# A change to a kernel

A Trainium2 kernel in Tile for eight cores. Each change is traced through the code before it is run; then its result is given, and at the end why.

## The inputs

From the reference program:

~~~python
kernel_name = 'mk_seq_postln_d1_jaxref_r4_203509'
~~~

The reference program's inputs, by name, type and shape, before any split over the cores:

~~~text
L0_attn_x: bfloat16 [2, 2048, 256]
L0_attn_WQ: bfloat16 [256, 256]
L0_attn_bQ: bfloat16 [256]
L0_attn_WK: bfloat16 [256, 256]
L0_attn_bK: bfloat16 [256]
L0_attn_WV: bfloat16 [256, 256]
L0_attn_bV: bfloat16 [256]
L0_attn_WO: bfloat16 [256, 256]
L0_attn_bO: bfloat16 [256]
L0_attn_rel_pos_table: bfloat16 [1023, 16]
L0_ffn_Wr: bfloat16 [48, 256]
L0_ffn_W1: bfloat16 [48, 4, 256, 256]
L0_ffn_b1: bfloat16 [48, 4, 256]
L0_ffn_W2: bfloat16 [48, 4, 256, 64]
L0_ffn_b2: bfloat16 [48, 4, 64]
~~~

## The kernel

This version passes the check below. Parts that the changes do not touch are left out, as marked.

~~~python
import ml_dtypes
import numpy as np
import concourse.bass as bass
import concourse.tile as tile
from concourse import mybir
AF = mybir.ActivationFunctionType
OP = mybir.AluOpType
AX = mybir.AxisListType
F32 = mybir.dt.float32
# ... lines 10 to 18 stand in the diff
    ident = np.eye(128, dtype=np.float32)
    perm = np.zeros((128, 128), np.float32)
    key = np.zeros(128, np.int64)
    for s in range(4):
        for m in range(32):
            key[32 * s + m] = 4 * (31 - m) + s
            perm[key[32 * s + m], 32 * s + m] = 1.0
    c = np.arange(4)[:, None, None]
    t = np.arange(128)
    mask_n = np.where(4 * t[None, :, None] + c >= key[None, None, :], 0.0, NEG).astype(np.float32)
    mask_t = np.where(4 * t[None, None, :32] + c >= key[None, :, None], 0.0, NEG).astype(np.float32)
# ... lines 30 to 55 stand in the diff
    mv = work.tile([128, 2], F32, name="mv", tag="mv", bufs=2)
    nc.vector.bn_aggr(mv[:], bs[:])
    rstd = work.tile([128, 1], F32, name="rstd", tag="rstd", bufs=2)
    nc.gpsimd.tensor_scalar(out=rstd[:], in0=mv[:, 1:2], scalar1=1e-5, scalar2=None, op0=OP.add)
    nc.gpsimd.tensor_tensor(out=rstd[:], in0=rstd[:], in1=mhalf[:, 0:1], op=OP.pow)
    nc.vector.tensor_scalar(out=out, in0=ps[:], scalar1=mv[:, 0:1], scalar2=rstd[:], op0=OP.subtract, op1=OP.mult)
class Counted:
    def __init__(self, engine):
        self.engine, self.cols = engine, 0.0
    def _count(self, out, weights):
        n = 1
        for d in out.shape[1:]:
            n *= d
        self.cols += n * weights.shape[0] * out.shape[0] / 16384
    def matmul(self, out, lhsT, rhs, **kw):
        self._count(out, lhsT)
        self.engine.matmul(out, lhsT, rhs, **kw)
    def transpose(self, out, in_, ident):
        self._count(out, in_)
        self.engine.transpose(out, in_, ident)
def attention(tc, ins, pools, st):
    nc = tc.nc
    T = Counted(nc.tensor)
    sb, work, psS, psO, psM, dram = pools
    pid_s = nc.sync.partition_id() % 4
    x = ins["L0_attn_x"]
    ca, cb = _consts()
    cat = nc.inline_tensor(ca.astype(ml_dtypes.bfloat16), "consts_a")
    cbt = nc.inline_tensor(cb.astype(ml_dtypes.bfloat16), "consts_b")
    cA = sb.tile([128, 385], BF, name="cA")
    cM = sb.tile([128, 160], BF, name="cM")
    warm = sb.tile([128, 512], BF, name="warm")
    nc.vector.memset(warm[:], 0.0)
    wact = sb.tile([128, 1], F32, name="wact")
    nc.scalar.activation(wact[:], warm[:, 0:1], AF.Exp)
# ... lines 91 to 107 left out
    nc.gpsimd.memset(VA[:, :, :, 16:32], 1.0)
    nc.sync.dma_start(out=cA[:], in_=cat[:, :])
    ident, perm, negI = cA[:, 0:128], cA[:, 128:256], cA[:, 256:384]
    ind = cA[:, 384:385]
    st["ident"] = ident
    wn = {}
    xn = [sb.tile([128, 4, 256], BF, name=f"xn{i}") for i in range(4)]
    xq = sb.tile([128, 4, 256], BF, name="xq")
    st["xq"] = xq
    tab = sb.tile([128, 4, 16], BF, name="tab")
    def ldw(nm):
        wn[nm] = sb.tile([128, 2, 256], BF, name=f"wn{nm}")
        nc.sync.dma_start(out=wn[nm][:], in_=ins["L0_attn_" + nm].rearrange("(a p) i -> p a i", p=128))
    def ldx(i):
        nc.sync.dma_start(out=xn[i][:], in_=x[0, 512 * i:512 * i + 512, :].rearrange("(k p) d -> p k d", p=128))
    ldw("WK")
    ldx(0)
    ldw("WQ")
    nc.sync.dma_start(
        out=xq[:], in_=x[0].rearrange("(n t c) d -> c t n d", t=128, c=4)[bass.ds(pid_s, 1)].squeeze(0))
    nc.sync.dma_start(out=tab[:], in_=ins["L0_attn_rel_pos_table"][511:1023, :].rearrange("(i p) h -> p i h", p=128))
    brow = sb.tile([1, 2, 512], BF, name="brow")
    nc.vector.memset(brow[:], 0.0)
    for j, nm in enumerate(("bK", "bQ")):
        nc.sync.dma_start(out=brow[:, j, :].rearrange("p (h e) -> p h e", e=32)[:, :, 0:16],
                          in_=ins["L0_attn_" + nm].rearrange("(h d) -> h d", d=16).unsqueeze(0))
    nc.sync.dma_start(out=cM[:], in_=cbt[bass.ds(pid_s, 1), :, :].squeeze(0))
    mask_n, mask_t = cM[:, 0:128], cM[:, 128:160]
    ldw("WV")
    for i in range(1, 4):
        ldx(i)
    ldw("WO")
    XT = sb.tile([128, 2, 2048], BF, name="XT")
    XQT = sb.tile([128, 2, 512], BF, name="XQT")
    vcopy = lambda o, i: nc.vector.tensor_copy(out=o, in_=i)
    acopy = lambda o, i: nc.scalar.copy(out=o, in_=i)
    OB = psO.tile([128, 512], F32, name="ob")
    def junk(n, lo=0, hi=512):
        for _ in range(n):
            T.matmul(OB[:, lo:hi], warm[:, 0:128], warm[:, lo:hi], start=hi - lo == 512, stop=True, skip_group_check=True)
    def wtrans(nm, dst, eng):
        pt = psM.tile([128, 2, 2, 128], BF, name="pt", tag="m")
        for it in range(2):
            for ot in range(2):
                T.transpose(pt[:, it, ot, :], wn[nm][:, ot, 128 * it:128 * it + 128], ident)
        if nm in ("WK", "WQ"):
            for it in range(2):
                o = dst[:, it, :].rearrange("p (h e) -> p h e", e=32)[:, :, 0:16]
                i = pt[:, it].rearrange("p o (h e) -> p (o h) e", e=16)
                eng(o, i)
        else:
            eng(dst[:], pt[:].rearrange("p i o e -> p i (o e)"))
    bkc = sb.tile([128, 4], F32, name="bkc")
    bqc = sb.tile([128, 4], F32, name="bqc")
    def bias_cols():
        pt = psM.tile([128, 8], F32, name="ptb", tag="m")
        for j in range(2):
            for g in range(4):
                T.matmul(pt[:, 4 * j + g:4 * j + g + 1], brow[:, j, 128 * g:128 * g + 128], ident[0:1, 0:1], start=True, stop=True)
        indf = sb.tile([128, 1], F32, name="indf")
        nc.vector.tensor_copy(out=indf[:], in_=ind)
        nc.vector.tensor_scalar(out=bkc[:], in0=pt[:, 0:4], scalar1=indf[:], scalar2=None, op0=OP.add)
        nc.vector.tensor_scalar(out=bqc[:], in0=pt[:, 4:8], scalar1=0.25, scalar2=None, op0=OP.mult)
    def xthalf(src, dst, i, pm, dt, eng):
        pt = psM.tile([128, 4, 128], BF, name="ptx", tag="m")
        for k in range(4):
            T.transpose(pt[:, k, :], src[:, k, 128 * dt:128 * dt + 128], pm)
        eng(dst[:, dt, 512 * i:512 * i + 512], pt[:].rearrange("p n e -> p (n e)"))
    def xtrans(src, dst, i, pm):
        for dt in range(2):
            xthalf(src, dst, i, pm, dt, (vcopy, acopy)[dt])
    KT, QA = {}, {}
    KTA = sb.tile([128, 4, 2048], BF, name="KTA")
    st["reuse"] = (KTA[:].rearrange("p g k -> p (g k)"), VA[:].rearrange("p k h e -> p (k h e)"))
    kdone = [0] * 4
    def kproj(g, j):
# ... lines 184 to 186 left out
        nc.vector.tensor_scalar(out=KT[g][:, 512 * j:512 * j + 512], in0=ps[:], scalar1=bkc[:, g:g + 1], scalar2=None, op0=OP.add)
        kdone[g] = j + 1
    def prep(g):
        ks, mp = KS[g % 2], MP[g % 2]
        mpv = mp[:].rearrange("p n (h e) -> p n h e", e=32)[:, :, :, 16]
        KT[g] = KTA[:, g, :]
        kproj(g, 0)
        for h in range(4):
            cp = (nc.gpsimd.tensor_copy, nc.vector.tensor_copy)[g == 0 and h % 2]
            cp(out=ks[32 * h:32 * h + 32, h, :], in_=KT[g][32 * h:32 * h + 32, 0:128])
        yield
        ps = psM.tile([128, 512], F32, name="psq", tag="m")
        for dt in range(2):
            T.matmul(ps[:], WQ[:, dt, 128 * g:128 * g + 128], XQT[:, dt, :], start=dt == 0, stop=dt == 1)
        qt = work.tile([128, 512], BF, name="qt", tag="qt", bufs=2)
        if g == 0:
            nc.scalar.activation(qt[:], ps[:], AF.Identity, bias=bqc[:, g:g + 1], scale=0.25)
        else:
            nc.vector.tensor_scalar(out=qt[:], in0=ps[:], scalar1=0.25, scalar2=bqc[:, g:g + 1], op0=OP.mult, op1=OP.add)
        yield
        if g > 1:
            kproj(g, 1)
            yield
        ps = psM.tile([128, 4, 128], F32, name="psn", tag="m")
        T.matmul(ps[:], qt[:, 0:128], ks[:], start=True, stop=False)
        T.matmul(ps[:], ident, mask_n.unsqueeze(1).broadcast_to([128, 4, 128]), start=False, stop=True)
        nc.vector.tensor_reduce(out=mpv[:, 0], in_=ps[:], op=OP.max, axis=AX.X)
        ps = psM.tile([128, 3, 4, 32], F32, name="psn2", tag="m")
        for n in range(1, 4):
            T.matmul(ps[:, n - 1], qt[:, 128 * n:128 * n + 128], ks[:, :, 0:32], start=True, stop=True)
        nc.vector.tensor_reduce(out=mpv[:, 1:4], in_=ps[:], op=OP.max, axis=AX.X)
        yield
        if g > 1:
            kproj(g, 2)
            yield
        ps = psM.tile([128, 512], F32, name="psp", tag="m")
        for n in range(4):
            T.matmul(ps[:, 128 * n:128 * n + 128], mp[:, n, :], negI, start=True, stop=True)
        qa = sb.tile([128, 512], BF, name=f"qa{g}")
        nc.vector.scalar_tensor_tensor(out=qa[:], in0=ps[:], scalar=0.25, in1=qt[:], op0=OP.mult, op1=OP.add)
        QA[g] = qa
        yield
        if g > 1:
            kproj(g, 3)
            yield
    vdone = [0]
    def vproj(k2, eng):
        ps = psM.tile([128, 2, 256], F32, name="psv", tag="m")
        for k in range(2):
            kb = 2 * k2 + k
            for dt in range(2):
                T.matmul(ps[:, k, :], XT[:, dt, 128 * kb:128 * kb + 128], WV[:, dt, :], start=dt == 0, stop=dt == 1)
        eng(VA[:, 2 * k2:2 * k2 + 2, :, 0:16], ps[:].rearrange("p k (h d) -> p k h d", d=16))
        vdone[0] = 2 * k2 + 2
    EB = sb.tile([128, 16, 160], BF, name="EB")
    def strips():
        pt = psM.tile([16, 4, 128], BF, name="ptt", tag="m")
        for i in range(4):
            T.transpose(pt[:, i, :], tab[:, i, :], ident)
        nb = sb.tile([16, 1], F32, name="nb")
        nc.vector.tensor_scalar(out=nb[:], in0=pt[:, 3, 127:128], scalar1=-1.0, scalar2=None, op0=OP.mult)
        ext = sb.tile([16, 512], BF, name="ext")
        nc.scalar.activation(ext[:], pt[:].rearrange("p i e -> p (i e)"), AF.Exp, bias=nb[:])
        CK["ext"] = ext
        strip_load(ext, 0.0, 1.0, EB)
    def strip_load(ext, masked, far, dst):
        if far == 0.0:
            nc.vector.memset(Fp[:, :, 0:34], masked)
            nc.vector.memset(Fp[:, :, 158:192], far)
        for r in range(7):
            lo = 33 if r < 3 else 32
            hi = 32 + (514 - r) // 4
            d0 = 4 * (lo - 32) + r - 3
            n = hi - lo + 1
            (nc.vector if r % 2 else nc.gpsimd).tensor_copy(out=Fp[:, r, lo:hi + 1], in_=ext[:, bass.ds(d0, n, step=4)])
        Fd = dram.tile([16, 7, 192], BF, name="Fd" if far else "Fd2")
        nc.sync.dma_start(out=Fd[:], in_=Fp[:])
        for s in range(4):
            b = Fd[:, bass.ds(pid_s + (3 - s), 1), 1:161]
            src = bass.AP(b.tensor, b.offset, [[1, 32], [7 * 192, 16], [1, 160]])
            nc.sync.dma_start(out=dst[32 * s:32 * s + 32, :, :], in_=src)
    RS = sb.tile([128, 4, 16], F32, name="RS")
    st["RS"] = RS
    ON = {}
# ... lines 271 to 299 stand in the diff
                n = min(b - 32 * kb, 160) - q0
                if n > 0:
                    nc.vector.tensor_tensor(out=p[:, :, off:off + n], in0=p[:, :, off:off + n],
                                            in1=EB[:, 4 * g:4 * g + 4, q0:q0 + n], op=OP.mult)
        def av():
            if i == 0:
                OT[ci, g] = OB[:, lo:hi]
            o = OT[ci, g]
# ... lines 308 to 315 stand in the diff
        nt = W // 128
        n0 = lo // 128
        ot = work.tile([128, W], BF, name="ot", tag="ot", bufs=2)
        vcopy(ot[:], OT[ci, g])
        yield
        pt = psM.tile([128, nt, 4, 32], BF, name="pto", tag="m")
        for n in range(nt):
            T.transpose(pt[:, n].rearrange("p h e -> p (h e)"), ot[:, 128 * n:128 * n + 128], ident)
        rs = RS[:, n0:n0 + nt, 4 * g:4 * g + 4]
        nc.vector.reciprocal(out=rs, in_=pt[:, :, :, 16])
        if ci not in ON:
            ON[ci] = sb.tile([128, nt, 256], BF, name=f"on{ci}")
        nc.vector.tensor_tensor(
            out=ON[ci][:, :, 64 * g:64 * g + 64].rearrange("p n (h d) -> p n h d", d=16),
            in0=pt[:, :, :, 0:16], in1=rs.unsqueeze(3).broadcast_to([128, nt, 4, 16]), op=OP.mult)
        yield
    ones1 = sb.tile([1, 128], BF, name="ones1")
    nc.vector.memset(ones1[:], 1.0)
    rrow = sb.tile([1, 256], BF, name="rrow")
    def orow():
        wtrans("WO", WO, vcopy)
        bv = sb.tile([128, 2], BF, name="bv")
        nc.gpsimd.dma_start(out=bv[:], in_=ins["L0_attn_bV"].rearrange("(a p) -> p a", p=128))
        bo = sb.tile([1, 256], BF, name="bo")
        nc.gpsimd.dma_start(out=bo[:], in_=ins["L0_attn_bO"][:].unsqueeze(0))
        yield
        ps = psM.tile([1, 256], F32, name="psr", tag="m")
        for dt in range(2):
            T.matmul(ps[:], bv[:, dt:dt + 1], WO[:, dt, :], start=dt == 0, stop=dt == 1)
        nc.vector.tensor_tensor(out=rrow[:], in0=ps[:], in1=bo[:], op=OP.add)
        yield
    X1 = sb.tile([128, 4, 256], BF, name="X1")
    st["X1"] = X1
# ... lines 349 to 351 left out
    def finish(ci):
        lo, hi = CHUNKS[ci]
        n0, nt = lo // 128, (hi - lo) // 128
        onT, lg = {}, {}
        def fa(n):
            pt = psM.tile([128, 2, 128], BF, name="ptf", tag="m")
            for dt in range(2):
                T.transpose(pt[:, dt, :], ON[ci][:, n, 128 * dt:128 * dt + 128], ident)
            onT[n] = work.tile([128, 2, 128], BF, name="onT", tag="onT", bufs=2)
            vcopy(onT[n][:], pt[:])
        def fb(n):
            ps = psM.tile([128, 256], F32, name="psy", tag="m")
            T.matmul(ps[:], ident, xq[:, n0 + n, :], start=True, stop=False)
# ... lines 365 to 367 left out
            layernorm(nc, work, mhalf, ps, X1[:, n0 + n, :])
# ... lines 369 to 386 left out
        nc.vector.tensor_scalar(out=c[:], in0=rs, scalar1=1e-30, scalar2=1e25, op0=OP.max, op1=OP.min)
        nc.vector.tensor_tensor(out=c[:], in0=c[:], in1=rs, op=OP.is_equal)
        nc.vector.tensor_reduce(out=ok[:, k:k + 1], in_=c[:], op=OP.add, axis=AX.XY)
    def flag_early():
        nc.vector.memset(ok[:], 512.0)
        jk = sb.tile([16, 512], BF, name="jk")
        nc.vector.tensor_scalar(out=jk[:], in0=CK["ext"][:], scalar1=1e-17, scalar2=1e17, op0=OP.max, op1=OP.min)
        nc.vector.tensor_tensor(out=jk[:], in0=jk[:], in1=CK["ext"][:], op=OP.is_equal)
        nc.vector.tensor_reduce(out=ok[0:16, 2:3], in_=jk[:], op=OP.add, axis=AX.X)
        yield
        rs_check(0, 3, 0)
        nc.vector.tensor_tensor(out=ok[:, 2:3], in0=ok[:, 2:3], in1=ok[:, 0:1], op=OP.add)
        yield
    def flag():
        rs_check(3, 4, 1)
        okb = sb.tile([128, 1], BF, name="okb")
        nc.vector.tensor_tensor(out=okb[:], in0=ok[:, 1:2], in1=ok[:, 2:3], op=OP.add)
        ps = psM.tile([1, 1], F32, name="psf", tag="m")
        T.matmul(ps[:], okb[:], st["C"][:, 256:257], start=True, stop=True)
        fl = sb.tile([1, 1], U32, name="fl")
        nc.vector.tensor_scalar(out=fl[:], in0=ps[:], scalar1=73727.5, scalar2=None, op0=OP.is_lt)
        st["flag"] = fl
    def exact():
        V, T = nc.vector, nc.tensor
        identf = st["CF"][:, 1006:1134]
        LB = EB
        pt = psM.tile([16, 4, 128], BF, name="xt0", tag="m")
        for i in range(4):
            T.transpose(pt[:, i, :], tab[:, i, :], ident)
        nb = sb.tile([16, 1], F32, name="xnb")
        V.tensor_scalar(out=nb[:], in0=pt[:, 3, 127:128], scalar1=-1.0, scalar2=None, op0=OP.mult)
        ext = sb.tile([16, 512], BF, name="xext")
        V.tensor_scalar(out=ext[:], in0=pt[:].rearrange("p i e -> p (i e)"), scalar1=nb[:], scalar2=None, op0=OP.add)
# ... lines 420 to 428 stand in the diff
                T.matmul(ps[:], WQ[:, dt, bass.ds(g * 128, 128)], XQT[:, dt, :], start=dt == 0, stop=dt == 1)
            qt = work.tile([128, 512], BF, name="xqt", tag="qt", bufs=2)
            V.tensor_scalar(out=qt[:], in0=ps[:], scalar1=0.25, scalar2=bqc[:, bass.ds(g, 1)], op0=OP.mult, op1=OP.add)
            def biased(q, pr, kb):
                w = 512 - 32 * kb
                n = min(w, 160)
                s = psS.tile([128, 2, 512], F32, name="xs", tag="s")
                for j in range(2):
                    h = 2 * pr + j
                    T.matmul(s[:, j, 0:w], ktg[32 * h:32 * h + 32, 128 * kb:128 * kb + 128],
                             q[32 * h:32 * h + 32, 32 * kb:512], start=True, stop=True, tile_position=(32 * h, 0))
# ... lines 440 to 446 stand in the diff
                        V.tensor_copy(out=mx[:], in_=s[:])
                    else:
                        V.tensor_tensor(out=mx[:, :, 512 - w:512], in0=mx[:, :, 512 - w:512], in1=s[:, :, 0:w], op=OP.max)
                for j in range(2):
                    pm = psM.tile([128, 4, 128], F32, name="xpm", tag="m")
                    for n in range(4):
                        T.transpose(pm[:, n, :], mx[:, j, 128 * n:128 * n + 128], identf)
                    V.tensor_reduce(out=mp[:, :, 32 * (2 * pr + j) + 16], in_=pm[:], op=OP.max, axis=AX.X)
            ps = psM.tile([128, 512], F32, name="xpp", tag="m")
            for n in range(4):
                T.matmul(ps[:, 128 * n:128 * n + 128], mp[:, n, :], negI, start=True, stop=True)
            qa = work.tile([128, 512], BF, name="xqa", tag="qt", bufs=2)
            V.scalar_tensor_tensor(out=qa[:], in0=ps[:], scalar=0.25, in1=qt[:], op0=OP.mult, op1=OP.add)
# ... lines 460 to 466 stand in the diff
                        T.matmul(OB[32 * h:32 * h + 32, 512 - w:512], vag[:, kb, h, :], e[:, j, 0:w],
                                 start=kb == 0, stop=True, tile_position=(0, 32 * h), skip_group_check=True)
            ot = work.tile([128, 512], BF, name="xot", tag="qt", bufs=2)
            V.tensor_copy(out=ot[:], in_=OB[:])
            pt = psM.tile([128, 4, 4, 32], BF, name="xpt", tag="m")
            for n in range(4):
                T.transpose(pt[:, n].rearrange("p h e -> p (h e)"), ot[:, 128 * n:128 * n + 128], ident)
            rs = work.tile([128, 4, 4], F32, name="xrs", tag="xrs", bufs=2)
            V.reciprocal(out=rs[:], in_=pt[:, :, :, 16])
            for ci, n0, nt in ((0, 0, 3), (1, 3, 1)):
                V.tensor_tensor(out=ON[ci][:, :, bass.ds(g * 64, 64)].rearrange("p n (h d) -> p n h d", d=16),
                                in0=pt[:, n0:n0 + nt, :, 0:16], in1=rs[:, n0:n0 + nt].unsqueeze(3).broadcast_to([128, nt, 4, 16]), op=OP.mult)
        for ci in range(2):
            for _ in finish(ci):
                pass
    st["flag_fn"], st["exact"] = flag, exact
    MS = {mybir.EngineType.PE, mybir.EngineType.Activation, mybir.EngineType.DVE}
    def streams():
        p1 = prep(1)
        X = lambda j, dt: (lambda: xthalf(xn[j], XT, j, perm, dt, (vcopy, acopy)[dt]))
        Vp = lambda k: (lambda: vproj(k, (acopy, vcopy)[k % 4 == 1]))
        Kp = lambda g, j: (lambda: kproj(g, j))
        P1 = lambda: next(p1)
        for f in (X(1, 0), X(1, 1), Vp(0), Kp(0, 1), P1, Vp(1), P1, X(2, 0), X(2, 1), Vp(2), P1, Kp(0, 2), Vp(3), P1,
                  X(3, 0), X(3, 1), Vp(4), Kp(0, 3), Kp(1, 1), Vp(5), Kp(1, 2), Vp(6), Kp(1, 3), Vp(7)):
            f()
            yield
# ... lines 494 to 502 stand in the diff
    st.update(OB=OB, junk=junk)
    fills = []
    pend = []
    def pump(k):
        done = 0
        while done < k and fills:
            try:
                next(fills[0])
                done += 1
            except StopIteration:
                fills.pop(0)
        return done
    def closed(d):
        if d[3]:
            e = oepi(d[4], d[5])
            next(e)
            fills.insert(0, e)
            if d[4] == 0 and d[5] == 3:
# ... lines 521 to 527 stand in the diff
        xtrans(xn[0], XT, 0, perm)
        wtrans("WQ", WQ, acopy)
        junk(1)
        bias_cols()
        p0 = prep(0)
        next(p0)
        xtrans(xq, XQT, 0, ident)
        junk(2)
        next(p0)
        strips()
        junk(2)
        next(p0)
        wtrans("WV", WV, acopy)
        junk(3)
        next(p0)
        junk(2)
        fills.append(streams())
# ... lines 545 to 552 stand in the diff
                    fills.append(st["moe_prep"]())
                    st["first_exchange"]()
# ... lines 555 to 582 stand in the diff
            if d is not pend[-1]:
                closed(d)
        pump(100)
        for _ in oepi(1, 3):
            pass
        for _ in finish(1):
            pass
G8 = [list(range(8))]
NIT = 5
def _consts2():
    p = np.arange(128)
    c = np.zeros((128, 128 + 128 + 128), np.float32)
    c[:, 0:128] = p[:, None] < p[None, :]
    c[:, 128:256] = p[:, None] <= p[None, :]
    c[:, 256:384] = 1.0
    f = np.zeros((128, 768 + 32 + 192 + 4 + 8 + 2 + 128 + 128 + 6 + 4), np.float32)
    f[:, 0:768] = np.tile(p, 6)[None, :]
    f[:, 768:800] = 32.0 - np.arange(32)[None, :]
    f[:, 800:992] = (np.arange(192) % 32 != 0)[None, :]
    f[:, 992:994] = [1, 2]
    f[:, 994:996] = [-3, -4]
    f[:, 996:1001] = 5.0 ** -np.arange(1, 6)[None, :] * 1.00001
    f[:, 1004] = p
    f[:, 1005] = p + 1
    f[:, 1006:1134] = np.eye(128)
    f[:, 1134:1262] = (p[:, None] % 6) == (p[None, :] % 6)
    f[0:6, 1262:1268] = np.eye(6)
    f[:, 1268:1272] = np.array([-127.5, -127.5, 3841.5, 3841.5])[None, :] / 128
    return c, f
def moe_load(tc, ins, pools, st):
    nc = tc.nc
    sb, work, psS, psO, psM, dram = pools
    ca, cf = _consts2()
    cat = nc.inline_tensor(ca.astype(ml_dtypes.bfloat16), "consts_c")
# ... lines 617 to 635 left out
    st.update(W1=W1, W2=W2, b1n=b1n, b2b=b2b, wrn=wrn)
# ... lines 637 to 641 left out
    for i in range(1):
# ... lines 643 to 645 left out
        st["acc"].append(acc)
# ... lines 647 to 649 left out
def moe_prep(tc, pools, st):
    nc = tc.nc
    sb, work, psS, psO, psM, dram = pools
    ident = st["ident"]
    pt = psM.tile([128, 2, 48], BF, name="ptw", tag="m")
    for dt in range(2):
        nc.tensor.transpose(pt[:, dt, :], st["wrn"][:, 128 * dt:128 * dt + 128], ident[0:48, 0:48])
# ... lines 657 to 661 left out
    nc.tensor.transpose(pt[:], st["b1n"][:], ident[0:48, 0:48])
# ... lines 663 to 666 left out
def logits(tc, pools, st, n):
    nc = tc.nc
    sb, work, psS, psO, psM, dram = pools
    X1, ident = st["X1"], st["ident"]
    pt = psM.tile([128, 2, 128], BF, name="ptl", tag="m")
    for dt in range(2):
        nc.tensor.transpose(pt[:, dt, :], X1[:, n, 128 * dt:128 * dt + 128], ident)
    xt = work.tile([128, 2, 128], BF, name="xt", tag="xt", bufs=2)
# ... lines 675 to 699 left out
def moe(tc, ins, outs, pools, st):
    nc = tc.nc
    sb, work, psS, psO, psM, dram = pools
# ... lines 703 to 708 left out
    ident, table, LR = st["ident"], st["table"], st["LR"]
    V, A, P, T = nc.vector, nc.scalar, nc.gpsimd, nc.tensor
# ... lines 711 to 717 left out
    mx = sb.tile([96, 8], F32, name="mx")
    V.max(mx[:], pt[:])
    m3 = sb.tile([96, 3], F32, name="m3")
    V.tensor_copy(out=m3[:, 0:2], in_=mx[:, 0:8:7])
    V.tensor_scalar(out=m3[:, 2:3], in0=mx[:, 7:8], scalar1=-1.0, scalar2=None, op0=OP.mult)
# ... lines 723 to 742 left out
    lo = sb.tile([96, 1], F32, name="lo")
    V.scalar_tensor_tensor(out=lo[:], in0=wd[:], scalar=-1e-6, in1=bb[0:96, 2:3], op0=OP.mult, op1=OP.subtract)
# ... lines 745 to 748 left out
    for it in range(NIT):
        stp = steps[:, it:it + 1]
        nth = work.tile([96, 2], F32, name="nth", tag="nth", bufs=2)
        V.tensor_scalar(out=nth[:], in0=kn, scalar1=stp, scalar2=lo[:], op0=OP.mult, op1=OP.subtract)
        th = work.tile([96, 2], F32, name="th", tag="th", bufs=2)
        V.tensor_scalar(out=th[:], in0=kp, scalar1=stp, scalar2=lo[:], op0=OP.mult, op1=OP.add)
        cn = work.tile([96, 4], F32, name="cn", tag="cn", bufs=2)
        ps = psM.tile([96, 4], F32, name="psc", tag="m")
        T.matmul(ps[:], onesf[:, 0:96], tgt, start=True, stop=False)
        for k in range(2):
            A.activation(ja[:], LT[:], AF.Sign, bias=nth[:, k:k + 1], accum_out=cn[:, 2 + k:3 + k])
# ... lines 760 to 762 left out
        q = work.tile([96, 4], F32, name="q", tag="q", bufs=2)
        s1 = work.tile([96, 1], F32, name="s1", tag="s1", bufs=2)
        V.tensor_scalar(out=q[:], in0=ps[:], scalar1=0.0, scalar2=None, op0=OP.is_ge, op1=OP.add, accum_out=s1[:])
        V.scalar_tensor_tensor(out=lo[:], in0=s1[:], scalar=stp, in1=lo[:], op0=OP.mult, op1=OP.add)
        if it == 1:
            A.activation(RH[:, :, 32:64], E[:], AF.Exp)
    lo6 = sb.tile([96, 6], F32, name="lo6")
    V.tensor_scalar(out=lo6[:], in0=sel6, scalar1=lo[:], scalar2=None, op0=OP.mult)
# ... lines 771 to 792 left out
    V.tensor_tensor(out=Ga[:], in0=iota, in1=oe[:, 0].unsqueeze(2).broadcast_to([128, 6, 128]), op=OP.is_ge)
    for h in range(2):
        V.tensor_tensor(out=Ga[:, 3 * h:3 * h + 3], in0=Ga[:, 3 * h:3 * h + 3], in1=Gb[:, 3 * h:3 * h + 3], op=OP.mult)
        for a in range(3 * h, 3 * h + 3):
            T.matmul(psr[:, a, :], Ga[:, a, :], RH[:, a, :], start=True, stop=True)
    D = sb.tile([128, 6], F32, name="D")
    V.scalar_tensor_tensor(out=D[:], in0=psr[:, :, 64], scalar=-1.0, in1=pcol1.broadcast_to([128, 6]), op0=OP.mult, op1=OP.add)
    eq = sb.tile([128, 6, 32], F32, name="eq")
    V.tensor_tensor(out=eq[:], in0=psr[:, :, 0:32], in1=D[:].unsqueeze(2).broadcast_to([128, 6, 32]), op=OP.is_equal)
    t1 = sb.tile([128, 6, 32], F32, name="t1")
    V.tensor_tensor(out=t1[:], in0=eq[:], in1=colw.unsqueeze(1).broadcast_to([128, 6, 32]), op=OP.mult)
    cs = sb.tile([128, 6], F32, name="cs")
    V.tensor_reduce(out=cs[:], in_=t1[:], op=OP.add, axis=AX.X)
    V.tensor_scalar(out=cs[:], in0=cs[:], scalar1=-128.0, scalar2=4096.0, op0=OP.mult, op1=OP.add)
    idx = sb.tile([128, 6], U32, name="idx")
    V.tensor_tensor(out=idx[:], in0=cs[:], in1=psr[:, :, 65], op=OP.add)
    xg = [sb.tile([128, 256], BF, name=f"xg{e}") for e in range(6)]
    def off_ap(e):
        return bass.IndirectOffsetOnAxis(ap=idx[:, e:e + 1], axis=0)
    for e in range(6):
        P.indirect_dma_start(out=xg[e][:], out_offset=None, in_=table[:], in_offset=off_ap(e), bounds_check=4095, oob_is_err=False)
    t2 = sb.tile([128, 6, 32], F32, name="t2")
    V.tensor_tensor(out=t2[:], in0=eq[:], in1=psr[:, :, 32:64], op=OP.mult)
    ws = sb.tile([128, 6], F32, name="ws")
    V.tensor_reduce(out=ws[:], in_=t2[:], op=OP.add, axis=AX.X)
    wsb = sb.tile([128, 6], BF, name="wsb")
    V.tensor_copy(out=wsb[:], in_=ws[:])
    ps = psM.tile([128, 6], F32, name="pss", tag="m")
    T.matmul(ps[:], ones, wsb[:], start=True, stop=True)
    wn = sb.tile([128, 6], F32, name="wnrm")
    V.reciprocal(out=wn[:], in_=ps[:])
    V.tensor_tensor(out=wn[:], in0=wn[:], in1=ws[:], op=OP.mult)
    junk = st["junk"]
    b1T, b2b = st["b1T"], st["b2b"]
    PH, HT, XG = {}, {}, {}
    bank = [psM.tile([128, 512], F32, name="pb", tag="m"), st["OB"]]
    ph2 = [psS.tile([128, 8, 128], F32, name=f"ph{i}", tag="s") for i in range(2)]
    for i in range(2):
        for h in range(2):
            T.matmul(ph2[i][:, 4 * h:4 * h + 4, :], ident, X1[:, 0:2, :], start=True, stop=True)
        T.matmul(bank[i][:], ident, X1[:, 0:2, :], start=True, stop=True)
    def hinit(e):
        PH[e] = ph2[e % 2]
        V.tensor_copy(out=PH[e][:], in_=b1T[:, e, :].unsqueeze(2).broadcast_to([128, 8, 128]))
    def xT(e):
        pt = psM.tile([128, 2, 128], BF, name="ptg", tag="m")
        for dt in range(2):
            T.transpose(pt[:, dt, :], xg[e][:, 128 * dt:128 * dt + 128], ident)
        XG[e] = work.tile([128, 2, 128], BF, name="xgT", tag="xgT", bufs=3)
        A.copy(out=XG[e][:], in_=pt[:])
    def w1(e):
        for k in range(8):
            for dt in range(2):
                T.matmul(PH[e][:, k, :], W1[:, e, k // 2, dt, 128 * (k % 2):128 * (k % 2) + 128], XG[e][:, dt, :],
                         start=False, stop=True, skip_group_check=True)
        HT[e] = work.tile([128, 8, 128], BF, name="hT", tag="hT", bufs=2)
        A.activation(HT[e][:], PH[e][:], AF.Gelu)
    def pinit(e):
        V.tensor_copy(out=bank[e % 2][:, 0:256], in_=b2b[:, e, :])
    def w2(e):
        py = bank[e % 2][:, 0:256]
        for s in range(4):
            for mt in range(2):
                T.matmul(py[:, 64 * s:64 * s + 64], HT[e][:, 2 * s + mt, :], W2[:, e, s, mt, :], start=False, stop=True,
                         skip_group_check=True)
        y = work.tile([128, 256], BF, name="y", tag="y", bufs=6)
        V.tensor_scalar(out=y[:], in0=py, scalar1=wn[:, e:e + 1], scalar2=None, op0=OP.mult)
        P.indirect_dma_start(out=st["acc"][0][:], out_offset=off_ap(e), in_=y[:], in_offset=None,
                             compute_op=OP.add, bounds_check=4095, oob_is_err=False)
    PA = [t.rearrange("p (r n d) -> p r n d", r=8, n=4) for t in st["reuse"]]
    AV = st["acc"][0][:].rearrange("(s n t) d -> s t n d", s=8, n=4)
    Z = {}
    res = sb.tile([128, 4, 256], BF, name="res")
    every = PA[1]
    ov = outs[0].rearrange("b (n t c) d -> b t c n d", n=4, c=4)
    def keep_warm(n):
        for _ in range(n):
            T.matmul(warmb[:], ident, X1[:, 0:2, :], start=True, stop=True)
    def zsum(n2, i, first, last):
        if first:
            Z[n2] = psS.tile([128, 2, 256], F32, name="z", tag="s")
        zz = Z[n2][:]
        if first:
            T.matmul(zz, ident, X1[:, 2 * n2:2 * n2 + 2, :], start=True, stop=False)
        for R in range(8):
            T.matmul(zz, ident, PA[i][:, R, 2 * n2:2 * n2 + 2, :], start=False, stop=last and R == 7)
    def norm(n2):
        mv = sb.tile([128, 2, 2], F32, name=f"mvz{n2}")
        for m in range(2):
            bs = work.tile([128, 6], F32, name="bs", tag="bs", bufs=2)
            V.bn_stats(bs[:], Z[n2][:, m, :])
            V.bn_aggr(mv[:, m, :], bs[:])
        rstd = sb.tile([128, 2], F32, name=f"rsz{n2}")
        P.tensor_scalar(out=rstd[:], in0=mv[:, :, 1], scalar1=1e-5, scalar2=None, op0=OP.add)
        P.tensor_tensor(out=rstd[:], in0=rstd[:], in1=st["mhalf"][:, 0:2], op=OP.pow)
        for m in range(2):
            n = 2 * n2 + m
            V.tensor_scalar(out=res[:, n, :], in0=Z[n2][:, m, :], scalar1=mv[:, m, 0:1], scalar2=rstd[:, m:m + 1],
                            op0=OP.subtract, op1=OP.mult)
    def store(n2):
        for b in range(2):
            for c in range(4):
                (nc.sync, nc.scalar)[c % 2].dma_start(out=ov[b, :, c, 2 * n2:2 * n2 + 2], in_=every[:, 4 * b + c, 2 * n2:2 * n2 + 2])
    hinit(0)
    hinit(1)
    xT(0)
    xT(1)
    w1(0)
    half = [PA[0][:, :, 2 * h:2 * h + 2, :] for h in range(2)]
    acc0 = st["acc"][0][:]
    def step(e):
        pinit(e - 1)
        if e < 5:
            xT(e + 1)
        w1(e)
        if e < 5:
            hinit(e + 1)
        w2(e - 1)
    for e in range(1, 6):
        step(e)
    pinit(5)
    w2(5)
    warmb = psM.tile([128, 512], F32, name="warmb", tag="m")
    with tc.collective(replica_groups=G8, shared_outs=half, shared_ins=[acc0], sems=2) as cc:
        i1 = [cc.remote_dma_broadcast_einops(half[h], AV[:, :, 2 * h:2 * h + 2, :], remote_sem=cc.sems[h],
                                             rearrange="R S t n d -> S t R n d") for h in range(2)]
        for h in range(2):
            cc.wait_inc(cc.sems[h], i1[h], acquire=[half[h]], acquire_for_writing=[acc0])
    keep_warm(46)
    zsum(0, 0, True, True)
    zsum(1, 0, True, True)
    norm(0)
    evh = [every[:, :, 2 * h:2 * h + 2] for h in range(2)]
    with tc.collective(replica_groups=G8, shared_outs=evh, sems=2) as cc:
        for n2 in range(2):
            if n2:
                norm(1)
            inc = cc.remote_dma_broadcast_einops(evh[n2], res[:, 2 * n2:2 * n2 + 2, :], remote_sem=cc.sems[n2], repeat="R p n d -> S p R n d")
        for n2 in range(2):
            cc.wait_inc(cc.sems[n2], inc, acquire=[evh[n2]])
    store(0)
    store(1)
def input_shard_spec():
    ex = ("core_a", "core_b", "hbm")
    return {
        "L0_attn_x": ("core_a", None, None),
        "L0_ffn_W1": (ex, None, None, None),
        "L0_ffn_b1": (ex, None, None),
        "L0_ffn_W2": (ex, None, None, None),
        "L0_ffn_b2": (ex, None, None),
    }
def kernel(tc, ins, outs):
    with tc.sbuf_pool(name="sb", bufs=1) as sb, tc.sbuf_pool(name="work", bufs=1) as work, \
            tc.psum_pool(name="psS", bufs=2) as psS, tc.psum_pool(name="psO", bufs=1) as psO, \
            tc.psum_pool(name="psM", bufs=3) as psM, \
            tc.tile_pool(name="dram", bufs=1, space=bass.MemoryType.DRAM) as dram:
        pools = (sb, work, psS, psO, psM, dram)
        st = {}
        def after_prep():
            moe_load(tc, ins, pools, st)
        st["after_prep"] = after_prep
        st["first_exchange"] = lambda: first_exchange(tc, pools)
        st["logits"] = lambda n: logits(tc, pools, st, n)
        st["moe_prep"] = lambda: moe_prep(tc, pools, st)
        attention(tc, ins, pools, st)
        bad = tc.nc.values_load(st["flag"][0:1, 0:1], min_val=0, max_val=1)
        with tc.If(bad > 0):
            st["exact"]()
        exchange(tc, pools, st)
        with tc.manual_schedule(engines={mybir.EngineType.PE, mybir.EngineType.Activation, mybir.EngineType.DVE, mybir.EngineType.Pool}):
            moe(tc, ins, outs, pools, st)
~~~

## The check

Each version is built for the chip and then run in the instruction-level simulator with its race detector on. The run must end, and the outputs must be finite and agree with the reference within bounds. A version can fail by a data race, a semaphore race, a deadlock, NaN or inf, wrong values, a read of memory that it has not written, or a refusal by the build. The simulator fills memory that was never written with NaN and refuses most reads of bytes that still belong to an earlier tile. Tile gives a tile its slot at its first write; tiles of one tag take their slots in the order in which the code first writes them, while other ready work may be reordered; a deadlock over slots is found when the kernel is built.

## Change 1, to the kernel above

~~~diff
--- before.py
+++ after.py
@@ -10,9 +10,9 @@
 BF = mybir.dt.bfloat16
 U32 = mybir.dt.uint32
 NEG = -30000.0
-M4 = 0
-PUMP = lambda i: 2 + i % 2 if i < 10 else 2 if i < 20 else 1 + i % 2 if i < 25 else 2
-WARM = 1900.0
+PUMP = lambda i: 1 + i % 2 if i < 20 else 1
+UW, PB, LAG = 256, 10, 5
+PREP = {16: 2, 26: 3}
 T0, T1, TN = 0, 384, 512
 CHUNKS = ((0, 384), (384, 512))
 def _consts():
@@ -30,26 +30,27 @@
     ind = np.zeros((128, 1), np.float32)
     ind[16::32] = 1.0
     return np.concatenate([ident, perm, -4.0 * ident, ind], 1), np.concatenate([mask_n, mask_t], 2)
-def _units(lo, hi):
-    pieces = [(kb, max(lo, 32 * kb), hi) for kb in range(16) if 32 * kb < hi]
+def _units(lo, hi, by_key):
+    pieces = []
+    for kb in range(16):
+        a = max(lo, 32 * kb)
+        while a < hi:
+            e = min(hi, a + UW)
+            pieces.append((kb, a, e))
+            a = e
     units = []
     for kb, a, b in pieces:
         w = b - a
         for u in units:
-            if u[1] + w <= 512:
+            if u[1] + w <= UW:
                 u[0].append((kb, a, b, u[1]))
                 u[1] += w
                 break
         else:
             units.append([[(kb, a, b, 0)], w])
+    if by_key:
+        units.sort(key=lambda u: max(p[0] for p in u[0]))
     return units
-def _pack(kbs, lo, hi):
-    off, out = 0, []
-    for kb in kbs:
-        a = max(lo, 32 * kb)
-        out.append((kb, a, hi, off))
-        off += hi - a
-    return out, off
 def layernorm(nc, work, mhalf, ps, out):
     bs = work.tile([128, 6], F32, name="bs", tag="bs", bufs=2)
     nc.vector.bn_stats(bs[:], ps[:])
@@ -271,29 +272,18 @@
     OT = {}
     def unit(ci, g, i, pieces, w):
         lo, hi = CHUNKS[ci]
-        p = work.tile([128, 4, 512], BF, name="p", tag="p", bufs=6)
-        def scores(pr):
-            s = psS.tile([128, 2, 512], F32, name="s", tag="s")
-            for kb, a, b, off in pieces:
-                for j in range(2):
-                    h = 2 * pr + j
-                    T.matmul(s[:, j, off:off + b - a], KT[g][32 * h:32 * h + 32, 128 * kb:128 * kb + 128],
-                                     QA[g][32 * h:32 * h + 32, a:b], start=True, stop=True, tile_position=(32 * h, 0))
-                if kb == 0 and lo == 0:
-                    for j in range(2):
-                        T.matmul(s[:, j, off:off + 32], ident, mask_t, start=False, stop=True, skip_group_check=True)
-            nc.scalar.activation(p[:, 2 * pr:2 * pr + 2, 0:w], s[:, :, 0:w], AF.Exp)
-        def scores4():
-            s = [psS.tile([128, 2, 512], F32, name="s", tag="s") for _ in range(2)]
+        p = work.tile([128, 4, UW], BF, name="p", tag="p", bufs=PB)
+        def scores():
+            s = psS.tile([128, 4, UW], F32, name="s", tag="s")
             for kb, a, b, off in pieces:
                 for h in range(4):
-                    T.matmul(s[h // 2][:, h % 2, off:off + b - a], KT[g][32 * h:32 * h + 32, 128 * kb:128 * kb + 128],
-                                     QA[g][32 * h:32 * h + 32, a:b], start=True, stop=True, tile_position=(32 * h, 0))
-                if kb == 0 and lo == 0:
+                    T.matmul(s[:, h, off:off + b - a], KT[g][32 * h:32 * h + 32, 128 * kb:128 * kb + 128],
+                             QA[g][32 * h:32 * h + 32, a:b], start=True, stop=True, tile_position=(32 * h, 0))
+            for kb, a, b, off in pieces:
+                if kb == 0 and a == 0:
                     for h in range(4):
-                        T.matmul(s[h // 2][:, h % 2, off:off + 32], ident, mask_t, start=False, stop=True, skip_group_check=True)
-            for pr in range(2):
-                nc.scalar.activation(p[:, 2 * pr:2 * pr + 2, 0:w], s[pr][:, :, 0:w], AF.Exp)
+                        T.matmul(s[:, h, off:off + 32], ident, mask_t, start=False, stop=True, skip_group_check=True)
+            nc.scalar.activation(p[:, :, 0:w], s[:, :, 0:w], AF.Exp)
         def bias():
             for kb, a, b, off in pieces:
                 q0 = a - 32 * kb
@@ -308,8 +298,8 @@
             for kb, a, b, off in pieces:
                 for h in range(4):
                     T.matmul(o[32 * h:32 * h + 32, a - lo:b - lo], VA[:, kb, 4 * g + h, :], p[:, h, off:off + b - a],
-                                     start=kb == 0, stop=b - a == 32, tile_position=(0, 32 * h), skip_group_check=True)
-        return scores, bias, av, scores4
+                                     start=kb == 0 and a == lo, stop=b - a == 32, tile_position=(0, 32 * h), skip_group_check=True)
+        return scores, bias, av
     def oepi(ci, g):
         lo, hi = CHUNKS[ci]
         W = hi - lo
@@ -420,9 +410,9 @@
         strip_load(ext, -1e30, 0.0, LB)
         mp = MP[0]
         with tc.For_i(0, 4, 1) as g:
-            ktg = work.tile([128, 2048], BF, name="xkt", tag="p", bufs=6)
+            ktg = work.tile([128, 2048], BF, name="xkt", tag="xp", bufs=4)
             V.tensor_copy(out=ktg[:], in_=KTA[:, bass.ds(g, 1), :].squeeze(1))
-            vag = work.tile([128, 16, 4, 32], BF, name="xva", tag="p", bufs=6)
+            vag = work.tile([128, 16, 4, 32], BF, name="xva", tag="xp", bufs=4)
             V.tensor_copy(out=vag[:], in_=VA[:, :, bass.ds(g * 4, 4), :])
             ps = psM.tile([128, 512], F32, name="xq0", tag="m")
             for dt in range(2):
@@ -440,7 +430,7 @@
                 V.tensor_tensor(out=s[:, :, 0:n], in0=s[:, :, 0:n], in1=LB[:, bass.ds(g * 4 + 2 * pr, 2), 0:n], op=OP.add)
                 return s, w
             for pr in range(2):
-                mx = work.tile([128, 2, 512], F32, name="xmx", tag="p", bufs=6)
+                mx = work.tile([128, 2, 512], F32, name="xmx", tag="xp", bufs=4)
                 for kb in range(16):
                     s, w = biased(qt, pr, kb)
                     if kb == 0:
@@ -460,7 +450,7 @@
             for kb in range(16):
                 for pr in range(2):
                     s, w = biased(qa, pr, kb)
-                    e = work.tile([128, 2, 512], BF, name="xe", tag="p", bufs=6)
+                    e = work.tile([128, 2, 512], BF, name="xe", tag="xp", bufs=4)
                     nc.scalar.activation(e[:, :, 0:w], s[:, :, 0:w], AF.Exp)
                     for j in range(2):
                         h = 2 * pr + j
@@ -494,9 +484,7 @@
     jobs = []
     order = ((0, 0), (1, 0), (0, 1), (0, 2), (0, 3), (1, 1), (1, 2), (1, 3))
     for ci, g in order:
-            ug = _units(*CHUNKS[ci])
-            if ci == 0 and g == 0:
-                ug = [_pack(k, *CHUNKS[0]) for k in ((0,), (1, 7), (2, 6), (3, 5), (4, 8, 9, 11), (10,))]
+            ug = _units(*CHUNKS[ci], ci == 0 and g == 0)
             for i, (pieces, w) in enumerate(ug):
                 jobs.append((ci, g, i, pieces, w, i == len(ug) - 1))
     NA = sum(1 for j in jobs if j[0] == 0)
@@ -521,7 +509,6 @@
                 fills.append(finish(0))
                 if "C" in st:
                     fills.append(flag_early())
-    LAG = 3
     with tc.manual_schedule(engines=MS):
         junk(6)
         wtrans("WK", WK, vcopy)
@@ -545,8 +532,8 @@
         if "after_prep" in st:
             st["after_prep"]()
         for idx, (ci, g, i, pieces, w, last) in enumerate(jobs):
-            if idx in (9, 15):
-                fills.append(prep({9: 2, 15: 3}[idx]))
+            if idx in PREP:
+                fills.append(prep(PREP[idx]))
             if ci == 0 and g == 3 and i == 1:
                 fills.append(orow())
                 if "moe_prep" in st:
@@ -555,28 +542,20 @@
             while g not in QA or kdone[g] <= max(p[0] for p in pieces) // 4:
                 assert fills
                 pump(1)
-            sc, bi, av, sc4 = unit(ci, g, i, pieces, w)
+            sc, bi, av = unit(ci, g, i, pieces, w)
             d = pend.pop(0) if len(pend) >= LAG else None
-            m4 = idx < M4
-            sc4() if m4 else sc(0)
+            sc()
             if d:
                 while vdone[0] <= d[6]:
                     assert fills
                     pump(1)
                 d[2]()
-            if not m4:
-                sc(1)
             if pend:
                 pend[-1][1]()
             pend.append((sc, bi, av, last, ci, g, max(p[0] for p in pieces)))
             if d:
                 closed(d)
             pump(PUMP(idx))
-            if idx < 26 and len({p[4] for p in pend}) == 1:
-                lo, hi = CHUNKS[1 - ci]
-                while T.cols < WARM:
-                    junk(1, lo, hi)
-            T.cols = max(0.0, T.cols - WARM)
         pend[-1][1]()
         for d in pend:
             d[2]()
~~~

### Trace

1. The diff in order.
- Constants: `M4` and `WARM` go; `PUMP` changes; `UW, PB, LAG = 256, 10, 5` and `PREP` arrive.
- `_units` cuts pieces at 256 columns, packs into 256 and can sort by key; `_pack` goes.
- `unit`: `p` becomes [128,4,256] BF with 10 slots. `scores` and `scores4` become one function on `s` [128,4,256] F32 (pool psS, tag "s"), with four heads in one tile and masks in a second loop.
- `av`: `start` also asks `a == lo`.
- `exact`: tag "p" becomes "xp" with 4 slots.
- Job list and main loop: units, prep points, lag, and no junk padding.

2. Units of chunk (0,384). The pieces are kb0 (0,256),(256,384); kb1 (32,288),(288,384); kb2 (64,320),(320,384); kb3 (96,352),(352,384); kb4 256 wide; kb5..kb11 of 224, 192, 160, 128, 96, 64, 32. First fit gives ten units: kb0a; kb0b+kb1b+kb3b; kb1a; kb2a; kb2b+kb6; kb3a; kb4; kb5+kb11; kb7+kb9; kb8+kb10. Widths are nine of 256 and one of 192, 2496 in all, which equals the sum of the pieces. Chunk (384,512) gives eight: pairs (0,1) to (10,11), then 12+13+15, then 14. All 72 jobs have `w` at most 256, so `p[:, h, off:off+b-a]` stays in range.

3. Does `av` still open its group properly in OB? Job i=0 is kb0a in chunk 0, also after sorting (largest key 0, and the sort is stable), and kb0 with a=384 in chunk 1. `start=kb == 0 and a == lo` clears the bank's bits for each 32-partition quadrant. Piece kb0b then comes with start False onto clear bits and overwrites. Later pieces add where written. Column tiles (0,32h) write separate quadrants, and units leave `pend` in order, so chunks do not interleave an open sum. `stop` now also falls on kb3b and, in chunk 1, before kb14; the Trainium skill's PSUM page says last_mm has no effect. Closed.

4. Bias slices: kb0b has q0=256 and n=160-256<0, so it is skipped. kb1a has q0=0 and n=160, within EB's 160. For kb9 in chunk 1, q0=96 and n=64. These hold.

5. Slots and pumping. A `p` tile lives through at most five pending units plus the current one, six against ten slots. `prep(2)` enters at job 16, and group 2 starts at job 28; `prep(3)` enters at 26, and group 3 starts at 38. The loop `while g not in QA ...` finds `fills` nonempty and pumps. Value stripes come from `streams`, already in `fills`. No starvation shows.

6. "xp" slots: xkt, xva and xmx are 4096 B each and xe 2048 B. xkt and xva live through the iteration, leaving two rotating slots for xmx and xe. Tag "p" falls from 24576 to 20480 B and "xp" adds 16384 B: growth of 12288 B per partition. Several allocations are in left-out lines, so no total can be formed. PSUM is unchanged: "s" is 4096 B, two banks, times two slots, plus one for OB and three for psM, which makes eight.

7. Banks inside the new `s`. Head h starts at byte 1024·h. Heads 0 and 1 occupy bytes 0..2047, the first bank; heads 2 and 3 occupy the second. The previous tile was [128,2,512], 2048 B per head, so each head had its own bank, and `scores4` kept that with `s[h // 2][:, h % 2, ...]`. For job 0, h=0 writes columns 0..255 of bank 0 and h=1 columns 256..511 of the same bank, on all 128 partitions.

8. Is anything ordering those two matmuls? They are issued as `tile_position=(32 * h, 0)`, hence row tiles 0 and 32, each with K=32. The lines stand in a plain loop over h with no wait between them, both on TensorE, so queue order is all there is. The Trainium skill's PSUM page states that different row tiles may not access one bank at the same time, that software must synchronise them, and that two such writes of one tiling mode into one bank × quadrant raise PSUM_COLLISION. The tensor engine page says row tiles overlap, with starts about 4 ns apart, against 256 columns of streaming. Tile tracks same-bank pairs of two engines, but for two TensorE instructions it leaves queue order, and the exception is precisely different row tiles in one bank. Nothing in the diff closes this.

9. How often? Job 0 does it for pairs (0,1) and (2,3). A middle job, such as kb2b+kb6, writes 64 and then 192 columns per head the same way. The last job, kb14 alone with w=64, puts h=0 at columns 0..63 and h=1 at 256..319 of one bank. Every one of the 72 units has it.

10. Second effect in the same bank. With `start=True`, h=1 clears the written bits of the whole bank on the same quadrants, head 0's included. The masks come only after all heads: `T.matmul(s[:, h, off:off + 32], ident, mask_t, start=False, ...)`. For h=0 and h=2 the bits are then clear, so the mask overwrites the scores in 32 columns instead of adding. For h=1 and h=3 it adds. Earlier, each head's bank had seen only its own start. So block 0 for the first 32 queries gets exp(0) or exp(-30000) in half the heads: finite, but wrong attention weights.

11. Reading `s[:, :, 0:w]` by one Exp covers two banks, all of it written for the heads' first w columns; a ScalarE read after TensorE writes is an ordinary tracked dependency. No unwritten read arises there.

12. Weighing. The collision of row tiles occurs in the first score unit and in every later one, and would be met while the run proceeds. The lost score under the mask is a wrong value seen only when outputs are compared, and touches a limited set of queries. Space, slots and pumping hold as far as printed. The forecast is that the bank conflict between unordered row-tile writes is reported first, with wrong values as the next possibility.

Verdict before the run: it fails with a data race (chance of passing: 9 in 100).

### Result

The version failed with a data race.

~~~text
concourse.bass_interp.WorkerRaceCondition: Worker process crashed during simulation: 2 (exit code 1), 3 (exit code 1)
Worker 2 raised bass_rust.PsumBankConflict: PSUM bank conflict (core 1): PE WRITE(s_344) and the earlier PE WRITE(s_344) both use PSUM bank 0, partitions 0-31, and nothing orders them: the earlier instruction is PE instruction #140 and engine PE is only synchronized with PE instructions through #134. PSUM collision: two Tensor Engine matmuls from different row tiles (stationary operands at SBUF partitions 0 and 32, tiling mode 32x128) write the same PSUM bank quadrant (partitions 0-127 and 0-127) without ordering. The PE array runs different row tiles of one tiling mode concurrently; on trn2 t [cut]
Prior Instruction I-345 :  PE Matmult wait:S[DVE_88]>=26 out=[dt.float32@s_344_set:[[1024, 128], [1, 256]]] in=[dt.bfloat16@qa0_303_set:[[512, 32], [1, 256]], dt.bfloat16@KTA_171_set:[[8192, 32], [1, 128]]] start_tensor_calc=True stop_tensor_calc=True tile_size=(32, 128) tile_position=(0, 0) ldweights=False  layer=timed_kernel
Current Instruction I-346 :  PE Matmult out=[dt.float32@s_344_set+256:[[1024, 128], [1, 256]]] in=[dt.bfloat16@qa0_303_set+16384:[[512, 32], [1, 256]], dt.bfloat16@KTA_171_set+262144:[[8192, 32], [1, 128]]] start_tensor_calc=True stop_tensor_calc=True tile_size=(32, 128) tile_position=(32, 0) ldweights=False  layer=timed_kernel
Prior Instruction Traceback:
File "kernel.py", line 936, in kernel
attention(tc, ins, pools, st)
File "kernel.py", line 547, in attention
sc()
File "kernel.py", line 280, in scores
T.matmul(s[:, h, off:off + b - a], KT[g][32 * h:32 * h + 32, 128 * kb:128 * kb + 128],
File "kernel.py", line 73, in matmul
self.engine.matmul(out, lhsT, rhs, **kw)
~~~

## Trying a fix

Steps 7 to 10 found this. I-345 and I-346 write `s_344` and `s_344_set+256` from row tiles at partitions 0 and 32, both in bank 0. Each head needs its own bank, which also cures the cleared bits under the mask. The rest of the message is cut.

~~~diff
--- before.py
+++ after.py
@@ -275,14 +275,15 @@
         p = work.tile([128, 4, UW], BF, name="p", tag="p", bufs=PB)
         def scores():
-            s = psS.tile([128, 4, UW], F32, name="s", tag="s")
-            for kb, a, b, off in pieces:
-                for h in range(4):
-                    T.matmul(s[:, h, off:off + b - a], KT[g][32 * h:32 * h + 32, 128 * kb:128 * kb + 128],
-                             QA[g][32 * h:32 * h + 32, a:b], start=True, stop=True, tile_position=(32 * h, 0))
-            for kb, a, b, off in pieces:
-                if kb == 0 and a == 0:
-                    for h in range(4):
-                        T.matmul(s[:, h, off:off + 32], ident, mask_t, start=False, stop=True, skip_group_check=True)
-            nc.scalar.activation(p[:, :, 0:w], s[:, :, 0:w], AF.Exp)
+            for pr in range(2):
+                s = psS.tile([128, 2, 512], F32, name="s", tag="s")
+                for kb, a, b, off in pieces:
+                    for j in range(2):
+                        h = 2 * pr + j
+                        T.matmul(s[:, j, off:off + b - a], KT[g][32 * h:32 * h + 32, 128 * kb:128 * kb + 128],
+                                 QA[g][32 * h:32 * h + 32, a:b], start=True, stop=True, tile_position=(32 * h, 0))
+                    if kb == 0 and a == 0:
+                        for j in range(2):
+                            T.matmul(s[:, j, off:off + 32], ident, mask_t, start=False, stop=True, skip_group_check=True)
+                nc.scalar.activation(p[:, 2 * pr:2 * pr + 2, 0:w], s[:, :, 0:w], AF.Exp)
         def bias():
             for kb, a, b, off in pieces:
~~~

Two tiles of two banks give the four heads four banks, and each slot is reused only after its Exp has read it. The mask now follows its own head's start with no other start in that bank between them. Each tile is still 4096 B, so psS keeps four banks and PSUM stays at eight. The 256-column units, lag and prep points remain. A fault in the left-out lines or in the new pumping could still show, but the build already accepted them. Chance of passing: 86 in 100.

The patched version passed the check.

The run confirms that the message is gone and that the values agree in the simulator; the patched version was not run on a chip. It cures the fault: each head's scores have their own bank. Separate banks are not strictly needed against the collision, since the rule also allows row tiles to write one bank when their writes are ordered; they also keep one head's start from clearing another's bits. Given up are the four-head score tile and its single Exp per unit. One unit now takes both "s" slots, so the next unit's first pair waits for this unit's first Exp. Moving the mask was not tested alone.

## Why change 1 failed

The rule comes from the Trainium skill's PSUM page: different row tiles of one tiling mode may not write one bank × quadrant unordered, and TensorE queue order does not order them. Before the change, 512 fp32 columns per head gave each head of a score tile its own 2 KiB bank. The fault is one of the chip too: the page measures error 1004 at four or more fp32 columns per matmul, and the reported matmuls write 256.

The trace in hindsight. The forecast was right, and steps 7 and 8 decided it. One detail of step 3 is false for chunk 0 of group 0. There the units are sorted by key, so kb1a (32,288) and kb2a (64,320) come before kb0b. Piece kb0b then finds the bits of columns 256 to 319 set and adds there, and overwrites only from 320 on. The sum is the same, so the step's conclusion stands.

Step 6 formed no SBUF total because of left-out allocations; the simulation started, so the build accepted the space.

Step 10's second fault, the mask overwriting the scores of heads 0 and 2, was not reached in a run. The patched version does not have it: a head's start clears only its own bank, and the mask follows its own piece, so it adds.

To carry over. When a PSUM tile is narrowed so that several heads fit one 2 KiB bank, check that matmuls of one tiling mode with different row `tile_position` do not write the same bank and quadrant without something other than queue order between them, and that no neighbour's `start=True` clears the bits a later `start=False` matmul relies on.
